# A change to a kernel

A Trainium2 kernel in raw Bass. Each change is traced through the code before it is run; then its result is given, and at the end why.

## The inputs

The reference program's inputs, by name, type and shape:

~~~text
x: float32 [16, 128, 512]
ctx_2048: float32 [16, 128, 512]
mask_BxS2_ik0: int32 [16, 128]
mask_Bx1xSxS2_ff0: float32 [16, 1, 128, 128]
L0_xattn_Wg: float32 [64, 128]
L0_xattn_bg: float32 [64]
L0_xattn_Wtheta: float32 [64, 128]
L0_xattn_btheta: float32 [64]
L0_xattn_Wphi: float32 [64, 128]
L0_xattn_bphi: float32 [64]
L0_xattn_Wz: float32 [128, 64]
L0_xattn_bz: float32 [128]
L0_xattn_gamma: float32 [128]
L0_xattn_beta: float32 [128]
L1_xattn_q_w: float32 [512, 512]
L1_xattn_q_b: float32 [512]
L1_xattn_kv_w: float32 [512, 1024]
L1_xattn_kv_b: float32 [1024]
L1_xattn_out_w: float32 [512, 512]
L1_xattn_out_b: float32 [512]
L1_xattn_postnorm_w: float32 [512]
L1_xattn_mlp_w1: float32 [512, 2048]
L1_xattn_mlp_b1: float32 [2048]
L1_xattn_mlp_w2: float32 [2048, 512]
L1_xattn_mlp_b2: float32 [512]
L2_xattn_ln1_w: float32 [512]
L2_xattn_ln1_b: float32 [512]
L2_xattn_ln2_w: float32 [512]
L2_xattn_ln2_b: float32 [512]
L2_xattn_maa_x: float32 [512]
L2_xattn_maa_w1: float32 [512, 160]
L2_xattn_maa_w2: float32 [5, 32, 512]
L2_xattn_maa_stack: float32 [1, 5, 512]
L2_xattn_time_decay: float32 [512]
L2_xattn_td_w1: float32 [512, 64]
L2_xattn_td_w2: float32 [64, 512]
L2_xattn_u: float32 [32, 16, 1]
L2_xattn_Wr: float32 [512, 512]
L2_xattn_Wk: float32 [512, 512]
L2_xattn_Wv: float32 [512, 512]
L2_xattn_Wg: float32 [512, 512]
L2_xattn_Wo: float32 [512, 512]
L2_xattn_gn_w: float32 [512]
L2_xattn_gn_b: float32 [512]
L2_xattn_ffn_maa_k: float32 [512]
L2_xattn_ffn_maa_r: float32 [512]
L2_xattn_Wfk: float32 [512, 512]
L2_xattn_Wfr: float32 [512, 512]
L2_xattn_Wfv: float32 [512, 512]
L3_xattn_Wq: float32 [512, 512]
L3_xattn_bq: float32 [512]
L3_xattn_Wk: float32 [512, 128]
L3_xattn_bk: float32 [128]
L3_xattn_Wv: float32 [512, 128]
L3_xattn_bv: float32 [128]
L3_xattn_Wo: float32 [512, 512]
L3_xattn_bo: float32 [512]
L3_xattn_gamma: float32 [512]
L3_xattn_beta: float32 [512]
~~~

## The kernel

This version passes the check below. Parts that the changes do not touch are left out, as marked.

~~~python
from contextlib import ExitStack
import concourse.bass as bass
from concourse import mybir
F32 = mybir.dt.float32
I32 = mybir.dt.int32
ALU = mybir.AluOpType
ACT = mybir.ActivationFunctionType
AX = mybir.AxisListType
B = 16
P = 128
D = 512
NC = D // P
# ... lines 13 to 723 left out
def layers23(nc, a, PS, sem, C, R, CS, ident, hsum, halfs, l1_out):
# ... lines 725 to 727 left out
    with ExitStack() as ctx:
# ... lines 729 to 770 left out
        rs = [sb(f"r_states{q}", [P, NC, P]) for q in range(2)]
        xcT = sb("xcT", [P, NC, P + 1])
        x1 = sb("x1", [P, D])
        st6b = sb("ln2_stats", [P, 6])
        mvb = sb("ln2_mean_var", [P, 2])
        veb = sb("ln2_var_eps", [P, 1])
        rstdb = sb("ln2_rstd", [P, 1])
        x3 = sb("x3", [P, D])
        og, dev, sq, gstd, grstd = state[0], state[1], kv[0], kv[1], kv[2]
        gated = rs[0]
        nx2 = flat(rs[1])
        sx2, xk2, xr2, kk, sig = kv[0], kv[1], state[0], state[1], flat(bonus)
        ctxT = sb("ctxT3", [P, NC, P])
        mask = sb("mask3", [P, P])
        x3T = sb("x3T", [P, NC, P])
        x3b = sb("x3_bo", [P, D])
        qT = sb("qT3", [P, G3, P])
        kS = sb("kT3", [P, P])
        kbd = sb("k_blocks", [P, KV3, P])
        v3 = sb("v3", [P, KV3 // 2, 2, V2])
        sc = [sb(f"scores{q}", [P, G3, P]) for q in range(3)]
        scT = [sb(f"probsT3_{q}", [P, G3, P]) for q in range(2)]
        nmax = sb("nmax3", [P, KV3, G3])
        rsum = sb("rsum3", [P, KV3, G3])
        rinv = sb("rinv3", [P, KV3, G3])
        rrep = sb("rinv3_repeated", [P, G3, KV3, D3])
        attn = sb("attn3", [P, G3, P])
        attnT = x3T
        y = rrep[:, :, :, :].rearrange("p a b d -> p (a b d)")
        lst6 = sb("ln3_stats", [P, 6])
        lmv = sb("ln3_mean_var", [P, 2])
        lve = sb("ln3_var_eps", [P, 1])
        lrstd = sb("ln3_rstd", [P, 1])
        out = sb("out3", [P, D])
        s_w2 = sem("l2_weights_loaded")
        s_w3 = sem("l3_weights_loaded")
        s_zero = sem("l23_zeros_made")
        s_inP = sem("p_inputs_loaded")
        s_inW = sem("w_inputs_loaded")
        s_inA = sem("a_inputs_loaded")
        s_hold = sem("l23_wait_held")
        s_dveP, s_dveW, s_dveA = sem("p_dve_step"), sem("w_dve_step"), sem("a_dve_step")
        s_var1 = sem("p_ln1_var_ready")
        s_rstd1 = sem("p_ln1_rstd_ready")
        s_nx1 = sem("p_ln1_ready")
        s_first1 = sem("p_first_row1_ready")
        s_z = sem("p_z_ready")
        s_xm = sem("p_mix_ready")
        s_wS = sem("p_decay_ready")
        s_ruk = sem("p_ruk_ready")
        s_scan = sem("w_states_ready")
        s_prod = sem("w_r_states_ready")
        s_sum = sem("w_sums_done")
        s_og = sem("w_outputs_read")
        s_sq = sem("w_gn_squares_ready")
        s_grstd = sem("w_gn_rstd_ready")
        s_scaled = sem("w_gn_scaled")
        s_gnorm = sem("w_gn_normed")
        s_gated = sem("w_gated_ready")
        s_var2 = sem("w_ln2_var_ready")
        s_rstd2 = sem("w_ln2_rstd_ready")
        s_nx2 = sem("w_ln2_ready")
        s_first2 = sem("w_first_row0_ready")
        s_xk2 = sem("w_ffn_k_ready")
        s_xr2 = sem("w_ffn_r_ready")
        s_kk = sem("w_ffn_kk_ready")
        s_x3 = sem("w_x_ready")
        s_x3b = sem("a_x_bo_ready")
        s_kbd = sem("a_k_blocks_ready")
        s_max = sem("a_max_ready")
        s_exp = sem("a_exp_ready")
        s_av = sem("a_values_weighted")
        s_rinv = sem("a_rinv_ready")
        s_rrep = sem("a_rinv_repeated")
        s_attn = sem("a_attention_ready")
        s_attnT = sem("a_attention_bias_added")
        s_var3 = sem("a_ln_var_ready")
        s_rstd3 = sem("a_ln_rstd_ready")
        s_out = sem("a_out_ready")
        s_store = sem("out_stored")
        OSUM, OAV = 2, 7
        rings = dict(pd=([3], NM), pa=([4], 8), w=([0, 1], JS + 8), ad=([5], KV3 + 1), aa=([6], 4 + KV3))
        S = {k: (sem(f"{k}_psum_ready"), sem(f"{k}_psum_free")) for k in rings}
        J_XA, J_T5, J_U1, J_K, J_Z, J_R, J_V, J_G = range(1, 9)
        J_BONUS, J_MEAN = 1, JS + 2
        J_GVAR, J_WO, J_XC, J_FK, J_FR, J_FV = (J_MEAN + k for k in range(1, 7))
        J3_X, J3_Q, J3_KV, J3_RINV = 1, 2, 3, 4 + KV3
# ... lines 858 to 878 stand in the diff
                for stage in "pwa":
                    if index[stage] is not None:
                        begin(stage, index[stage])
                for name, *k in ORDER:
                    if index[name[0]] is not None and name in segments:
                        segments[name](index[name[0]], *k)
            step(0, None, None)
            step(1, 0, None)
            with eng.Fori(2, B) as i:
                step(i, i - 1, i - 2)
            step(None, B - 1, B - 2)
            step(None, None, B - 1)
        with nc.Block() as block:
            @block.sync
            def _(sp):
                def load_p(i):
                    sp.dma_start(x[:, :], l1_out[i]).then_inc(s_inP, 16)
                    sp.dma_start(row1[:, :], a["row1"][i]).then_inc(s_inP, 16)
                def load_w(i):
                    sp.dma_start(s0[:, :, :], a["state"][i]).then_inc(s_inW, 16)
                    sp.dma_start(xres[:, :], l1_out[i]).then_inc(s_inW, 16)
                    sp.dma_start(row0[:, :], a["row0"][i]).then_inc(s_inW, 16)
                def load_a(i):
                    sp.dma_start(ctxT[:, :, :], a["ctxT"][i]).then_inc(s_inA, 16)
                    sp.dma_start(mask[:, :], a["mask3"][i]).then_inc(s_inA, 16)
                def reload_p(i):
                    sp.wait_ge(s_nx1, i)
                    sp.wait_ge(s_first1, i)
                    load_p(i)
                def reload_w(i):
                    sp.wait_ge(s_scan, JS * i)
                    sp.wait_ge(s_var2, i)
                    sp.wait_ge(s_first2, i)
                    load_w(i)
                def reload_a(i):
                    sp.wait_ge(s_max, KV3 * i)
                    load_a(i)
                load_p(0)
                sp.dma_start(maa_w1[:, :, :], a["maa_w1"]).then_inc(s_w2, 16)
                sp.dma_start(maa_w2[:, :], a["maa_w2"][0:P]).then_inc(s_w2, 16)
                sp.dma_start(maa_w2b[:, :], a["maa_w2"][P:2 * P]).then_inc(s_w2, 16)
                sp.dma_start(td_w1[:, :, :], a["td_w1"]).then_inc(s_w2, 16)
                sp.dma_start(td_w2[:, :], a["td_w2"]).then_inc(s_w2, 16)
                for n in ("Wk", "Wr", "Wv", "Wg"):
                    sp.dma_start(W[n][:, :, :], a[n]).then_inc(s_w2, 16)
                load_w(0)
                reload_p(1)
                for t, n in ((spread, "spread"), (gather, "gather"), (blocks, "blocks"), (W["Wo"], "Wo"),
                             (W["Wfk"], "Wfk"), (W["Wfr"], "Wfr"), (W["Wfv"], "Wfv"), (W["Wq3"], "Wq3"),
                             (Wk3, "Wk3"), (Wv3, "Wv3"), (W["Wo3"], "Wo3")):
                    sp.dma_start(t[:, :, :], a[n]).then_inc(s_w3, 16)
                load_a(0)
                reload_w(1)
                with sp.Fori(2, B) as i:
                    reload_p(i)
                    reload_a(i - 1)
                    reload_w(i)
                reload_a(B - 1)
            @block.gpsimd
            def _(pool):
                PD, PA, WR, AA = ring("pd"), ring("pa"), ring("w"), ring("aa")
                for t in (t5[:, :, :], t5b[:, :], u1[:, :], wS[:, :, 0:1], v3[:, :, :, :]):
                    nc.gpsimd.memset(t, 0.0).then_inc(s_zero, 1)
                nc.gpsimd.memset(eps5[:, :], 1e-5).then_inc(s_zero, 1)
                def power(dst, src):
                    return nc.gpsimd.tensor_tensor(dst, src, halfs[:, 0:1], ALU.pow)
                def p_ln1(i):
                    pool.wait_ge(s_inP, 32 * i + 32)
                    if not isinstance(i, int) or i > 0:
                        pool.wait_ge(s_z, i)
                    pool.sem_inc(s_hold, 1)
                    nc.gpsimd.tensor_copy(xaT[:, :, 0], row1[:, :]).then_inc(s_first1, 1)
                    pool.wait_ge(s_var1, i + 1)
                    power(rstd[:, :], ve[:, :]).then_inc(s_rstd1, 1)
                def p_mix(i, f):
                    pool.wait_ge(PD.free, PD.read(i, f + 1))
                    nc.gpsimd.tensor_tensor(xm[f][:, :, :], xm[f][:, :, :], xaT[:, :, 1:P + 1], ALU.add)\
                        .then_inc(s_xm, 1)
                def w_step(i, j):
                    if not 1 <= j <= JS:
# ... lines 959 to 965 left out
                def w_out(i):
# ... lines 967 to 971 left out
                def a_x(i):
                    pool.wait_ge(s_x3, i + 1)
                    nc.gpsimd.tensor_tensor(x3b[:, :], x3[:, :], R("bo3"), ALU.add).then_inc(s_x3b, 1)
                def a_kv(i):
# ... lines 976 to 979 left out
                def a_norm(i):
# ... lines 981 to 984 left out
                def a_out(i):
                    pool.wait_ge(s_var3, i + 1)
                    power(lrstd[:, :], lve[:, :]).then_inc(s_rstd3, 1)
                steps(pool, dict(p_ln1=p_ln1, p_mix=p_mix, w_step=w_step, w_out=w_out, a_x=a_x,
                                 a_kv=a_kv, a_norm=a_norm, a_out=a_out), lambda stage, i: None)
            @block.tensor
            def _(pe):
# ... lines 992 to 1025 left out
                def p_xa(i):
                    pe.wait_ge(s_nx1, i + 1)
                    turn4(PA, nx)
                def p_t5(i):
# ... lines 1030 to 1038 left out
                def p_mix(i, f):
                    b = PD.next()
                    pe.wait_ge(PD.free, PD.count)
                    if f == 0:
                        pe.wait_ge(PA.free, PA.read(i, J_T5))
# ... lines 1044 to 1047 left out
                def p_u1(i):
# ... lines 1049 to 1054 left out
                def p_w(i):
                    b = PA.next()
                    pe.wait_ge(PA.free, PA.count)
                    pe.wait_ge(PA.free, PA.read(i, J_U1))
# ... lines 1059 to 1066 left out
                def w_bonus(i):
# ... lines 1068 to 1081 left out
                def w_mean(i):
                    pe.wait_ge(s_og, i + 2)
                    over_head(WR, 1, og)
                def w_var(i):
                    pe.wait_ge(s_sq, i + 1)
                    over_head(WR, 1, sq)
                def w_out(i):
                    pe.wait_ge(s_gated, i + 1)
                    token_major(WR, W["Wo"], gated)
                def w_xc(i):
                    pe.wait_ge(s_nx2, i + 1)
                    turn4(WR, nx2)
                def w_fk(i):
                    pe.wait_ge(s_xk2, i + 1)
                    channel_major(WR, W["Wfk"], xk2)
                def w_fr(i):
                    pe.wait_ge(s_xr2, i + 1)
                    token_major(WR, W["Wfr"], xr2)
                def w_fv(i):
                    pe.wait_ge(s_kk, i + 1)
                    token_major(WR, W["Wfv"], kk)
                def a_x(i):
                    pe.wait_ge(s_x3, i + 1)
                    turn4(AA, x3)
                def a_q(i):
                    pe.wait_ge(AA.free, AA.read(i, J3_X))
                    channel_major(AA, W["Wq3"], x3T)
                def a_kv(i):
# ... lines 1110 to 1117 left out
                def a_score(i, u):
# ... lines 1119 to 1125 left out
                def a_turn(i, u):
                    pe.wait_ge(s_exp, KV3 * i + u + 1)
                    turn4(AA, flat(sc[u % 3]))
                def a_value(i, u):
# ... lines 1130 to 1134 left out
                def a_norm(i):
                    pe.wait_ge(s_rrep, i + 1)
                    turn4(AA, y)
                def a_out(i):
# ... lines 1139 to 1141 left out
                steps(pe, dict(p_xa=p_xa, p_t5=p_t5, p_mix=p_mix, p_u1=p_u1, p_w=p_w, p_k=projected(0, "Wk"),
                               p_r=projected(3, "Wr"), p_v=projected(2, "Wv"), p_g=projected(4, "Wg"),
                               w_bonus=w_bonus, w_step=w_step, w_mean=w_mean, w_var=w_var, w_out=w_out, w_xc=w_xc,
                               w_fk=w_fk, w_fr=w_fr, w_fv=w_fv, a_x=a_x, a_q=a_q, a_kv=a_kv, a_score=a_score,
                               a_turn=a_turn, a_value=a_value, a_norm=a_norm, a_out=a_out), begin)
            @block.scalar
            def _(act):
# ... lines 1149 to 1165 left out
                def p_xa(i):
# ... lines 1167 to 1170 left out
                def p_t5(i):
# ... lines 1172 to 1178 left out
                def p_u1(i):
                    ps = next_bank(PA)
                    nc.scalar.activation(u1[0:DD, :], ps[0:DD, 0:P], ACT.Tanh).then_inc(PA.free, 1)
                def p_w(i):
# ... lines 1183 to 1186 left out
                    act.wait_ge(PA.free, PA.read(i, J_Z))
# ... lines 1188 to 1190 left out
                def p_k(i):
# ... lines 1192 to 1195 left out
                def p_r(i):
# ... lines 1197 to 1200 left out
                def p_v(i):
                    ps = next_bank(PA)
                    nc.scalar.activation(vT[:, :, :], c4(ps), ACT.Copy).then_inc(PA.free, 1)
                def p_g(i):
# ... lines 1205 to 1209 left out
                def w_mean(i):
# ... lines 1211 to 1213 left out
                def w_var(i):
                    nc.scalar.activation(gstd[:, :, :], c4(next_bank(WR)), ACT.Sqrt, bias=eps5[:, :]).then_inc(WR.free, 1)
                def w_gnorm(i):
# ... lines 1217 to 1221 left out
                def w_xc(i):
                    scaled(xcT, next_bank(WR), "ln2_w", "ln2_b", WR.free)
                def w_fk(i):
# ... lines 1225 to 1227 left out
                def w_fr(i):
                    nc.scalar.activation(sig, next_bank(WR)[:, :], ACT.Tanh, scale=0.5).then_inc(WR.free, 1)
                def a_x(i):
                    nc.scalar.activation(x3T[:, :, :], c4(next_bank(AA)), ACT.Copy).then_inc(AA.free, 1)
                def a_q(i):
# ... lines 1233 to 1236 left out
                def a_kv(i):
# ... lines 1238 to 1242 left out
                def a_exp(i, u):
# ... lines 1244 to 1248 left out
                def a_turn(i, u):
# ... lines 1250 to 1253 left out
                def a_norm(i):
# ... lines 1255 to 1257 left out
                def a_out(i):
                    act.wait_ge(s_out, i + 1)
                    act.dma_start(a["out"][i], out[:, :]).then_inc(s_store, 16)
                steps(act, dict(p_xa=p_xa, p_t5=p_t5, p_u1=p_u1, p_w=p_w, p_k=p_k, p_r=p_r, p_v=p_v, p_g=p_g,
                                w_mean=w_mean, w_var=w_var, w_gnorm=w_gnorm, w_xc=w_xc, w_fk=w_fk, w_fr=w_fr, a_x=a_x, a_q=a_q,
                                a_kv=a_kv, a_exp=a_exp, a_turn=a_turn, a_norm=a_norm, a_store=a_out), begin)
                act.wait_ge(s_store, 16 * (B + 1))
            @block.vector
            def _(dve):
# ... lines 1267 to 1286 left out
                def p_ln1(i):
                    dve.wait_ge(s_inP, 32 * i + 32)
                    layer_norm_stats(x[:, :], st6, mv, ve, 1e-5, E["p"], s_dveP, s_var1)
                def p_xa(i):
# ... lines 1291 to 1293 left out
                def p_shift(i):
                    dve.wait_ge(PA.free, PA.read(i, J_XA))
# ... lines 1296 to 1303 left out
                def p_mix(i, f):
# ... lines 1305 to 1310 left out
                def p_ruk(i):
                    dve.wait_ge(PA.free, PA.read(i, J_R))
# ... lines 1313 to 1316 left out
                def p_gate(i):
                    dve.wait_ge(PA.free, PA.read(i, J_G))
# ... lines 1319 to 1321 left out
                def w_bonus(i):
                    ps = next_bank(WR)
                    dve.wait_ge(PA.free, PA.read(i, J_V))
# ... lines 1325 to 1342 left out
                def w_og(i):
                    dve.wait_ge(s_sum, JS * i + JS)
                    nc.vector.tensor_tensor(og[:, :, :], c4(PS[OSUM]), bonus[:, :, :], ALU.add).then_inc(s_og, 1)
                def w_mean(i):
# ... lines 1347 to 1349 left out
                def w_scale(i):
# ... lines 1351 to 1355 left out
                def w_gate(i):
# ... lines 1357 to 1359 left out
                def w_out(i):
# ... lines 1361 to 1363 left out
                def w_ln2(i):
# ... lines 1365 to 1367 left out
                def w_xc(i):
# ... lines 1369 to 1379 left out
                def w_fv(i):
# ... lines 1381 to 1393 left out
                def a_score(i, u):
# ... lines 1395 to 1403 left out
                def a_rinv(i):
                    dve.wait_ge(s_exp, KV3 * i + KV3)
                    nc.vector.reciprocal(rinv[:, :, :], rsum[:, :, :]).then_inc(s_rinv, 1)
                def a_norm(i):
# ... lines 1408 to 1410 left out
                def a_out(i):
# ... lines 1412 to 1416 left out
                def a_ln(i):
# ... lines 1418 to 1426 left out
                steps(dve, dict(p_ln1=p_ln1, p_xa=p_xa, p_shift=p_shift, p_mix=p_mix, p_ruk=p_ruk, p_gate=p_gate,
                                w_bonus=w_bonus, w_step=w_step, w_og=w_og, w_mean=w_mean,
                                w_scale=w_scale, w_gate=w_gate, w_out=w_out, w_ln2=w_ln2, w_xc=w_xc, w_fv=w_fv,
                                a_score=a_score, a_rinv=a_rinv, a_norm=a_norm, a_out=a_out, a_ln=a_ln), begin)
# ... lines 1431 to 1553 left out
~~~

## The check

Each version is built for the chip and then run in the instruction-level simulator with its race detector on. The run must end, and the outputs must be finite and agree with the reference within bounds. A version can fail by a data race, a semaphore race, a deadlock, NaN or inf, wrong values, a read of memory that it has not written, or a refusal by the build. The simulator fills memory that was never written with NaN and refuses most reads of bytes that still belong to an earlier tile. The race detector takes semaphore waits and drains, with what follows from them, as order. Queue order serves between TensorE's matmuls and transposes, except in the row-tile case below; on another engine it does not order a compute instruction's write after an earlier compute instruction's read, whatever the distance. It also counts as data races, when nothing orders them, two engines on one PSUM bank and 32-partition quadrant, reads included; two matmuls from different row tiles of one tiling mode into one bank and quadrant; and two Pool instructions in which different Q7 cores both read or both write the same 16 partitions, the cores being counted from each operand's start partition. A wait on an engine's compute instruction covers its earlier compute instructions. Most reads of SBUF or PSUM bytes last written under another tensor's name are refused, padding included.

## Change 1, to the kernel above

~~~diff
--- before.py
+++ after.py
@@ -858,21 +858,21 @@
         J3_WO = KV3 + 1
         def ring(k):
             return Ring(*S[k], *rings[k])
-        beside = {0: [("a_q",)], 1: [("p_xa",)], 2: [("a_kv",)], 3: [("p_shift",)], 4: [("p_t5",)],
-                  5: [("a_score", 0)], 6: [("p_mix", 0), ("a_exp", 0)], 7: [("a_score", 1)],
-                  8: [("p_mix", 1), ("a_turn", 0), ("a_exp", 1)], 9: [("a_score", 2)],
-                  10: [("p_mix", 2), ("a_value", 0), ("a_turn", 1), ("a_exp", 2)], 11: [("a_score", 3)],
-                  12: [("p_mix", 3), ("a_value", 1), ("a_turn", 2), ("a_exp", 3)], 13: [("a_score", 4)],
-                  14: [("p_mix", 4), ("a_value", 2), ("a_turn", 3), ("a_exp", 4)]}
-        ORDER = [("a_x",), ("p_ln1",), ("w_bonus",)]
+        beside = {1: [("a_x",)], 2: [("p_xa",)], 3: [("a_q",)], 4: [("p_shift",)], 5: [("a_kv",)], 7: [("p_t5",)],
+                  8: [("a_score", 0)], 9: [("p_mix", 0), ("a_exp", 0)], 10: [("a_score", 1)],
+                  11: [("p_mix", 1), ("a_turn", 0), ("a_exp", 1)], 12: [("a_score", 2)],
+                  13: [("p_mix", 2), ("a_value", 0), ("a_turn", 1), ("a_exp", 2)], 14: [("a_score", 3)],
+                  15: [("p_mix", 3), ("a_value", 1), ("a_turn", 2), ("a_exp", 3)], 16: [("a_score", 4)],
+                  17: [("p_mix", 4), ("a_value", 2), ("a_turn", 3), ("a_exp", 4)]}
+        ORDER = [("p_ln1",), ("w_bonus",)]
         for j in range(JS + LAG):
             ORDER += [("w_step", j)] + beside.get(j, [])
-        ORDER += [("p_u1",), ("a_score", 5), ("w_og",), ("a_exp", 5), ("p_k",), ("w_mean",), ("p_w",), ("a_value", 3),
-                  ("a_turn", 4), ("w_var",), ("a_score", 6), ("p_r",), ("p_ruk",), ("w_scale",), ("w_gnorm",), ("a_exp", 6),
-                  ("w_gate",), ("w_out",), ("a_value", 4), ("a_turn", 5), ("a_score", 7), ("p_v",), ("w_ln2",),
-                  ("a_exp", 7), ("w_xc",), ("a_value", 5), ("a_turn", 6), ("p_g",), ("a_rinv",), ("w_fk",),
-                  ("a_value", 6), ("a_turn", 7), ("w_fr",), ("p_gate",), ("a_value", 7), ("a_norm",), ("w_fv",),
-                  ("a_out",), ("a_ln",), ("a_store",)]
+        ORDER += [("w_og",), ("p_u1",), ("a_score", 5), ("w_mean",), ("a_exp", 5), ("p_w",), ("a_value", 3), ("a_turn", 4),
+                  ("w_var",), ("a_score", 6), ("w_scale",), ("w_gnorm",), ("w_gate",), ("a_exp", 6), ("p_k",),
+                  ("a_value", 4), ("a_turn", 5), ("p_r",), ("a_score", 7), ("a_exp", 7), ("p_ruk",), ("w_out",),
+                  ("a_value", 5), ("a_turn", 6), ("p_v",), ("w_ln2",), ("w_xc",), ("a_value", 6), ("a_turn", 7),
+                  ("p_g",), ("w_fk",), ("a_rinv",), ("a_value", 7), ("a_norm",), ("w_fr",), ("w_fv",),
+                  ("p_gate",), ("a_out",), ("a_ln",), ("a_store",)]
         def steps(eng, segments, begin):
             def step(p, w, av):
                 index = dict(p=p, w=w, a=av)
~~~

### Trace

1. The diff, hunk by hunk.
 - `beside`: the `p` and `a` segments are spread over different `w_step` slots. The highest key goes from 14 to 17, and `a_q`, `a_kv`, `p_t5`, `a_score` and `p_mix` move later. Rings `pa`, `pd`, `aa` and `ad` are touched through issue order.
 - `ORDER` head: `("a_x",)` leaves the head and goes beside step 1 (ring `aa`, `s_x3`, `x3T`, `x3b`).
 - `ORDER` tail: `w_og` goes ahead of `p_u1`; `p_k` goes behind `p_w`; `p_r` and `p_ruk` go behind `w_gate`; `w_out`, `a_rinv`, `w_fr` and `p_gate` also move. Rings `pa` (bank 4) and `w` (banks 0, 1) are touched, with their `free` semaphores.
 - No segment body, buffer, shape or constant is altered. In particular the line `J_XA, J_T5, J_U1, J_K, J_Z, J_R, J_V, J_G = range(1, 9)` stays as it is.

2. How the order is used. Every engine runs `for name, *k in ORDER` and calls a segment only if `name in segments`. Each engine's program is therefore `ORDER` filtered by its own table, and all five engines agree on the relative order. A reorder can break a kernel in two ways: a wait inside a segment counts on something now issued later, or a position constant no longer names the right job.

3. Ring `aa`. The constants are `J3_X, J3_Q, J3_KV, J3_RINV = 1, 2, 3, 4 + KV3`, with `4 + KV3` jobs in the ring. The new order of its PE segments is `a_x` (step 1), `a_q` (3), `a_kv` (5), `a_turn` 0 to 7, `a_norm`. That gives positions 1, 2, 3, then the turns 4 to 3 + KV3, then 4 + KV3. All agree with the constants. The turn of u still follows `a_exp` of u in each case: `a_exp` 4 is at step 17 and `a_turn` 4 is in the tail. This closes for the counts.

4. Ring `ad`, constant `J3_WO = KV3 + 1`. The scores 0 to 7 come in order and `a_out` is last, so the count is KV3 + 1. Ring `pd` holds `p_mix` 0 to 4, still ascending (steps 9, 11, 13, 15, 17), matching `PD.read(i, f + 1)`. Both close.

5. Ring `w`. The constants are `J_BONUS, J_MEAN = 1, JS + 2`, followed by GVAR, WO, XC, FK, FR, FV as `J_MEAN + 1` to `+ 6`. The new PE order is `w_bonus`, the steps, `w_mean`, `w_var`, `w_out`, `w_xc`, `w_fk`, `w_fr`, `w_fv`. That is the same sequence as before, so every position holds.

6. Ring `pa`: `pa=([4], 8)`, one bank and 8 jobs per trip. The constants number XA 1, T5 2, U1 3, K 4, Z 5, R 6, V 7, G 8. The old `ORDER` had `p_xa`, `p_t5`, `p_u1`, `p_k`, `p_w`, `p_r`, `p_v`, `p_g`, which fits exactly when Z is the job of `p_w`.
 The new `ORDER` has `("p_u1",)`, `("p_w",)`, then `("p_k",)`, `("p_r",)`, `("p_v",)`, `("p_g",)`. Job 4 is now `p_w` and job 5 is `p_k`, while `J_K` is still 4 and `J_Z` still 5. The question is whether any wait inside the affected segments uses these two numbers.

7. ScalarE's `p_w` has, in print, `act.wait_ge(PA.free, PA.read(i, J_Z))`. The lines just before it (1183 to 1186) and just after it (1188 to 1190) are left out. The meaning of `PA.read(i, J)` can be fixed from its other uses: `p_mix` on PE waits for `PA.read(i, J_T5)` after the T5 job, and `p_shift` on VectorE waits for `PA.read(i, J_XA)`. The pool waits for `PD.read(i, f + 1)` in `p_mix` f. It is the value of `free` once job J of trip i has been read, so with 8 jobs per trip and one added for the ring's one bank it is 8·i + J + 1. For i = 0 and `J_Z` the value is 6.

8. Who can raise `PA.free` to 6. `free` rises by one for each PSUM read of a job: `nc.scalar.activation(u1[0:DD, :], ps[0:DD, 0:P], ACT.Tanh).then_inc(PA.free, 1)` in `p_u1`, and the same form in `p_v`. With the one added for the bank, jobs 1, 2 and 3 (XA, T5, U1) bring it to 4. ScalarE's own read in `p_w` of job 4 can bring it to 5. The increment to 6 belongs to the job of `p_k`.
 The tables show who handles that job. ScalarE has `p_k=p_k`; VectorE's table has `p_ln1`, `p_xa`, `p_shift`, `p_mix`, `p_ruk`, `p_gate` and no `p_k`; the pool has `p_ln1` and `p_mix` only, and PSUM is closed to that engine. The reader of the K bank is therefore ScalarE, in `p_k`.

9. Trip 0 by hand, `step(0, None, None)`, where only `p` segments run.
 - PE issues XA, T5, the mixes and U1. `p_w` waits for `PA.free` at `PA.count` and at `PA.read(0, J_U1)` = 4. Both are met, so Z is written to bank 4 as job 4.
 - ScalarE reads U1 (`free` = 4), enters `p_w` and can take `free` to 5.
 - PE goes on to `p_k`. With one bank it needs job 4 read, `free` = 5. It may write K and then moves to `p_r`, which needs `free` = 6.
 - ScalarE waits in `p_w` for `free` >= 6. The increment to 6 comes from its own `p_k`, the next segment in its queue. The Trainium skill's architecture page gives each engine one instruction stream with its own program counter, so ScalarE does not pass the wait to reach `p_k`.
 - PE stops at `p_r` waiting for 6, ScalarE at 6, and VectorE at `p_ruk` with `PA.read(0, J_R)` = 7.

10. Can something else free the wait? A second increment of `PA.free` per job would make `PA.count` and the 8 jobs of the ring disagree in the passing code, where `p_w` was job 5 and its wait for 6 was a wait for its own read. Earlier trips cannot help either: at trip 0 there are none, and at trip i the need 8·i + 6 still exceeds the 8·i + 5 that is reachable. The wait is short by one on every schedule.

11. Remaining places, briefly.
 - `J_K` = 4 has no printed user; with the swap it would name Z, a wait too early at worst, and it lies behind the stop if it belongs to `p_k` or later.
 - `p_ruk` waits `J_R` = 6 and `p_gate` waits `J_G` = 8; R, V and G keep their positions.
 - Keys 15 to 17 of `beside` need `JS + LAG` above 17; the values of `JS` and `LAG` are left out. Should a key be dropped, `p_mix` 3 or 4 would vanish, which is no cure for `p_w`.
 - The moves of `a` and `w` segments do not run in trip 0, so no fault of theirs can come ahead of the stop.

12. Weighing. For the `p` stage the only relative change in trip 0 is the swap of `p_w` and `p_k`, and that swap leaves a ScalarE wait for a count that its own later segment must supply. This is certain on every schedule and met in the first trip. No data race is seen ahead of it, since the other `p` segments keep their mutual order. The forecast is that the run stops with ScalarE, PE and VectorE blocked on `PA.free`.

Verdict before the run: it deadlocks (chance of passing: 3 in 100).

### Result

The version deadlocked.

~~~text
DeadlockException: Deadlock detected!
simulate(): machine quiescent with 55 timeline(s) still parked — deadlock:
  core 0 I-1736: parked on SemWait { wait: SyncWait { sync_type: semaphore, id: 168, ant_name: Some("w_states_ready"), wait_mode: sem_ge_imm, wait_value: Some(16), wait_reg: None }, receive_overhead_ns: 0 }
  core 0 I-1817: parked on SemWait { wait: SyncWait { sync_type: semaphore, id: 160, ant_name: Some("p_ln1_var_ready"), wait_mode: sem_ge_imm, wait_value: Some(2), wait_reg: None }, receive_overhead_ns: 35 }
  core 0 I-2179: parked on SemWait { wait: SyncWait { sync_type: semaphore, id: 201, ant_name: Some("pa_psum_free"), wait_mode: sem_ge_imm, wait_value: Some(6), wait_reg: None }, receive_overhead_ns: 29 }
[cut]
~~~

## Trying a fix

Steps 6 to 10 found this fault. The `pa_psum_free` wait for 6 fits PE's `p_r`, behind ScalarE's stuck `J_Z` = 5. The waits for `w_states_ready` and `p_ln1_var_ready` follow. Renumbering Z as 4 and K as 5 keeps the new order.

~~~diff
--- before.py
+++ after.py
@@ -852,5 +852,5 @@
         rings = dict(pd=([3], NM), pa=([4], 8), w=([0, 1], JS + 8), ad=([5], KV3 + 1), aa=([6], 4 + KV3))
         S = {k: (sem(f"{k}_psum_ready"), sem(f"{k}_psum_free")) for k in rings}
-        J_XA, J_T5, J_U1, J_K, J_Z, J_R, J_V, J_G = range(1, 9)
+        J_XA, J_T5, J_U1, J_Z, J_K, J_R, J_V, J_G = range(1, 9)
         J_BONUS, J_MEAN = 1, JS + 2
         J_GVAR, J_WO, J_XC, J_FK, J_FR, J_FV = (J_MEAN + k for k in range(1, 7))
~~~

With `J_Z` = 4, the wait in `p_w` is met by ScalarE's own read of Z, so `p_k` can supply 6 and `p_r` 7. Any left-out use of `J_K` now names the right job. No job total changes. The risk is a hidden one: a consumer that relied on `s_wS` also covering `p_k`, or a buffer order in the moved `a` and `w` segments, which trip 0 never exercised. Passing is the likelier outcome. Chance of passing: 77 in 100.

The patched version passed the check.

The run confirms that the new order passes with `J_Z` = 4 and `J_K` = 5, and that no second fault shows in the check; the patched version was not run on a chip. The patch cures the fault: the wait in `p_w` now asks for Z's own read. It adds no wait and gives up no part of the change. Whether left-out lines use `J_K` stays open, as the forecast's "Any" allows.

## Why change 1 failed

The deciding rule comes from the code: a wait must not need an increment that is issued later on the waiting engine's own queue. `J_Z` counted one job too many for the new order, and that job was read only by the later `p_k`.

Before the change, `p_k` preceded `p_w`, so the same number named Z's own read and the wait could be met.

A chip would hang too (not run): the Trainium skill's hang page lists unsatisfiable semaphore waits as a cause.

The trace in hindsight. The trace's forecast of a deadlock was right. Steps 6 to 9 decided it.

A step is false. Step 2 says "Every engine runs `for name, *k in ORDER`" and "all five engines agree"; `steps` is called by Pool, PE, ScalarE and VectorE, four engines, while Sync has its own loop. Its "two ways" also leave out a third: a wait on an engine's compute instruction covers that engine's earlier compute instructions, so a reorder can take away an order that a buffer's reuse relied on. The finding depends on neither point.

Step 9's PE wait agrees with the message; its ScalarE and VectorE waits are not in the printed part. That Z is the job of `p_w`, and that `p_w` reads it once before its wait, rested on left-out lines. The passing run of the patched version agrees with both. It also answers step 11's doubt about dropped keys as far as the check can see, since the keys of `beside` were left as they were.

To carry over. When jobs of a counted ring are reordered, compare the new issue order with the constants that number the jobs, and check that each wait's value can be reached without an increment from a later segment of the waiting engine, or from another engine's work that must itself wait for such a segment.
